# A change to a kernel

A Trainium2 kernel in raw Bass. Each change is traced through the code before it is run; then its result is given, and at the end why.

## The inputs

From the reference program:

~~~python
kernel_name = 'mk_audio_tower_d1_tok_audfeat512_r4_58e2a1'
~~~

The reference program's inputs, by name, type and shape:

~~~text
x: float32 [64, 750, 2]
L0_tok_W: float32 [256, 128]
L0_tok_b: float32 [128]
L0_tok_gamma: float32 [128]
L0_tok_beta: float32 [128]
L0_attn_W_dq: float32 [128, 64]
L0_attn_W_uq: float32 [64, 128]
L0_attn_W_qr: float32 [64, 16]
L0_attn_W_dkv: float32 [128, 85]
L0_attn_W_ukv: float32 [85, 256]
L0_attn_W_kr: float32 [128, 16]
L0_attn_W_o: float32 [128, 128]
L0_attn_q_ln_g: float32 [64]
L0_attn_q_ln_b: float32 [64]
L0_attn_kv_ln_g: float32 [85]
L0_attn_kv_ln_b: float32 [85]
L0_ffn_Wuz: float32 [256, 128]
L0_ffn_buz: float32 [256]
L0_ffn_Wwz: float32 [256, 256]
L0_ffn_bwz: float32 [256]
L0_ffn_Wur: float32 [256, 128]
L0_ffn_bur: float32 [256]
L0_ffn_Wwr: float32 [256, 256]
L0_ffn_bwr: float32 [256]
L0_ffn_Wu: float32 [256, 128]
L0_ffn_bu: float32 [256]
L0_ffn_Ww: float32 [256, 256]
L0_ffn_bw: float32 [256]
L0_ffn_Wo: float32 [128, 256]
L0_ffn_bo: float32 [128]
~~~

## The kernel

This version passes the check below. Parts that the changes do not touch are left out, as marked.

~~~python
from contextlib import ExitStack
import numpy as np
import concourse.bass as bass
from concourse import mybir
F32 = mybir.dt.float32
BF16 = mybir.dt.bfloat16
ALU = mybir.AluOpType
ACT = mybir.ActivationFunctionType
AX_X = mybir.AxisListType.X
B = 64
T = 10
NT = T // 2
D = 128
PATCH = 256
HEADS, DH, R = 8, 16, 2
HD = DH + R
DQ, DKV = D // 2, 2 * D // 3
H = 256
KC = H // 128
SCALE = float(HD) ** -0.5
LOWEST = float(np.finfo(np.float32).min)
EPS_TOK, EPS = 1e-3, 1e-5
TOKW = 0
WDOWN = TOKW + 2 * D
WKR = WDOWN + DQ + DKV
WOUT = WKR + HEADS * R
PACK_A = WOUT + D
WX = 0
WH = WX + 3 * H
WO = WH + 3 * KC * H
BIAS_X = WO + KC * D
BIAS_H = BIAS_X + 3 * KC
PACK_G = BIAS_H + 3 * KC
RG, ZG, CG = range(3)
UPQ = D + HEADS * R + 2 * HEADS * R
ROT = UPQ - D
LATENT = DQ + DKV
GROUPS = [[0], [1, 2], [3, 4]]
GROUP_STAGES = ("proj", "norm_tok", "norm_pre", "x_norm_turn", "down", "norm_down", "down_turn", "up_q")
PART = 3
def parts(j):
    S = 2 * j + 2
    n = -(-S // PART)
    return [(S * i // n, S * (i + 1) // n) for i in range(n)]
def attention(j):
    S = 2 * j + 2
    out = []
    for i, (a, b) in enumerate(parts(j)):
        out.append((("prod", j, i), 0.07 + 0.15 * (b - a), False))
        out.append((("reduce", j, i), 0.07 + 0.15 * (b - a), False))
    out.append((("softmax", j), 0.2 + 0.02 * S, False))
    out.append((("weigh", j), 0.2, True))
    for m in range(2):
        out.append((("mix", j, m), 0.07 + 0.067 * S, m == 0))
    out.append((("mix_norm", j), 0.2, False))
    out.append((("mix_turn", j), 0.0, True))
    out.append((("attn_out", j), 0.0, True))
    out.append((("stats_gru", j), 0.3, True))
    out.append((("norm_gru", j), 0.32, True))
    out.append((("gru_in_turn", j), 0.0, True))
    return out
def order():
    o = [("x_turn", 0)]
    lag = 1
    for n, s in enumerate(GROUP_STAGES):
        o.append((s, 0))
        if n == 0:
            o.append(("x_turn", 1))
        if n >= lag:
            o.append((GROUP_STAGES[n - lag], 1))
    o += [("up_kv", 0)]
    rest = [(s, 1) for s in GROUP_STAGES[len(GROUP_STAGES) - lag:]] + [("up_kv", 1), ("up_kv", 2)]
    rest += [(s, 2) for s in GROUP_STAGES]
    for stage, _, behind in attention(0):
        if behind and rest:
            o.append(rest.pop(0))
        o.append(stage)
    later = [(s, 0.3, True) for s in rest] + [(("up_kv", j), 0.0, False) for j in (3, 4)]
    later = attention(1) + later
    for j in range(2, NT):
        later += attention(j)
    later.reverse()
    def slot(budget):
        first = True
        while later and budget > 0:
            stage, cost, behind = later[-1]
            if behind and not first:
                break
            later.pop()
            o.append(stage)
            budget -= cost
            first = False
    for j in range(NT):
        while any(st == ("gru_in_turn", j) for st, _, _ in later):
            slot(1e9)
        o.append(("gru_x", j))
        for t in (2 * j, 2 * j + 1):
            o.append(("gru_reset", t))
            slot(0.8)
            o.append(("gru_update", t))
            o.append(("gru_candidate", t))
            slot(1.0)
        o.append(("out", j))
    return o
ORDER = order()
KEEP = (8, {})
def audio_tower(nc, x, pack_a, pack_q, pack_kv, rows, pack_g, rope, out):
    with ExitStack() as ctx:
        def sb(name, shape, dt=F32):
            return ctx.enter_context(nc.sbuf_tensor(name, shape, dt))
        def bank(name):
            return ctx.enter_context(nc.psum_tensor(name, [128, 512], F32))
        def sem(name):
            return ctx.enter_context(nc.semaphore(name))
# ... lines 115 to 120 left out
        row_b = sb("row_b", [1, 2 * D])
        gamma_b = sb("gamma_b", [128, 2 * D])
        cs = sb("cs", [128, NT, 2, ROT])
        ident = sb("ident", [128, 128])
        ones = sb("ones", [1, 128])
# ... lines 126 to 130 left out
        hn = sb("hn", [128, NT, D])
        hg = sb("hg", [128, NT, D])
        h1 = sb("h1", [128, NT, D])
        xn = sb("xn", [128, NT, D])
# ... lines 135 to 137 left out
        cn = sb("cn", [128, NT, LATENT])
# ... lines 139 to 145 left out
        prod = sb("prod", [128, T, HEADS, HD])
# ... lines 147 to 152 left out
        prod_v = sb("prod_v", [128, T, HEADS, DH])
# ... lines 154 to 157 left out
        xg = sb("xg", [128, NT, D])
        xgT = sb("xgT", [128, T, B])
        stats = sb("stats", [128, NT, 5, 6])
        mv = sb("mv", [128, NT, 5, 2])
        ve = sb("ve", [128, 5, NT])
        rstd = sb("rstd", [128, 5, NT])
        hs = sb("hs", [128, KC, T, B])
        tr = sb("tr", [128, KC, B])
        tz = sb("tz", [128, KC, B])
        tc = sb("tc", [128, KC, B])
# ... lines 168 to 170 left out
        ot = sb("ot", [128, NT, D])
        o = sb("o", [128, NT, D])
        turn_ps = bank("turn_ps")
        mm_ps = bank("mm_ps")
        kv_ps = bank("kv_ps")
        res_ps = bank("res_ps")
# ... lines 177 to 183 left out
        s_gamma = sem("s_gamma")
# ... lines 185 to 195 left out
        NORMS = ("tok", "pre", "down", "gru")
        s_stats = {n: sem(f"s_stats_{n}") for n in NORMS}
        s_mv = {n: sem(f"s_mv_{n}") for n in NORMS}
        s_ve = {n: sem(f"s_ve_{n}") for n in NORMS}
        s_rstd = {n: sem(f"s_rstd_{n}") for n in NORMS}
        s_hn = sem("s_hn")
        s_hg = sem("s_hg")
        s_h1 = sem("s_h1")
        s_xn = sem("s_xn")
# ... lines 205 to 207 left out
        s_down = sem("s_down")
        s_cn = sem("s_cn")
# ... lines 210 to 215 left out
        s_q_plain = sem("s_q_plain")
        s_rot_parts = sem("s_rot_parts")
        s_q_rot = sem("s_q_rot")
        s_k_rot = sem("s_k_rot")
        s_k = sem("s_k")
        s_v = sem("s_v")
        s_prod = sem("s_prod")
        s_sc = sem("s_sc")
        s_masked = sem("s_masked")
        s_mx = sem("s_mx")
        s_scm = sem("s_scm")
        s_p = sem("s_p")
        s_den = sem("s_den")
        s_rden = sem("s_rden")
        s_prod_v = sem("s_prod_v")
        s_mixed = sem("s_mixed")
# ... lines 232 to 235 left out
        s_h2h = sem("s_h2h")
        s_xg = sem("s_xg")
# ... lines 238 to 250 left out
        s_ot = sem("s_ot")
        s_o = sem("s_o")
        s_stored = sem("s_stored")
        block = ctx.enter_context(nc.Block())
        def w_x(g, m):
            return w_g[:, WX + g * H + m * 128:WX + g * H + (m + 1) * 128]
        def w_h(g, kc, m):
            at = (g * KC + kc) * H + m * 128
            return w_hs[:, at:at + 128]
        def w_o(kc):
            at = 3 * KC * H + kc * D
            return w_hs[:, at:at + D]
        def r_cols(m, t):
            return rz_ps[m][:, (t % 2) * B:(t % 2 + 1) * B]
        def z_cols(m, t):
            return rz_ps[m][:, (2 + t % 2) * B:(3 + t % 2) * B]
        def c_cols(m, t):
            return c_ps[m][:, (t % 2) * B:(t % 2 + 1) * B]
        def parts_done(j):
            return sum(len(parts(i)) for i in range(j))
        def tiles_done(g):
            return GROUPS[g][-1] + 1
        @block.sync
        def _(sp):
            sp.dma_start(x_sb[:, :], x[:, 0:(T + 1) * D]).then_inc(s_x, 16)
            sp.dma_start(gamma_b[:, :], rows[1:2, :].broadcast_to([128, 2 * D])).then_inc(s_gamma, 16)
            sp.dma_start(w_kv[:, :], pack_kv).then_inc(s_wkv, 16)
            sp.dma_start(w_g[:, :], pack_g).then_inc(s_wg, 16)
            for stage, j, *_ in ORDER:
                if stage == "out":
                    sp.wait_ge(s_o, j + 1)
                    for par in range(2):
                        sp.dma_start(out[:, 2 * j + par, :], o[par * B:(par + 1) * B, j, :]).then_inc(s_stored, 16)
            sp.wait_ge(s_stored, 16 * T)
        @block.gpsimd
        def _(pool):
            nc.gpsimd.memset(warm[:, :], 0.0).then_inc(s_warm, 1)
            nc.gpsimd.memset(ident[:, :], 0.0).then_inc(s_const, 1)
            nc.gpsimd.memset(ones[:, :], 1.0).then_inc(s_const, 1)
            nc.gpsimd.memset(minus_half[:, :], -0.5).then_inc(s_const, 1)
            pool.wait_ge(s_const, 3)
            nc.gpsimd.affine_select(out=ident[:, :], in_=ident[:, :], compare_op=ALU.not_equal, fill=1.0, base=0,
                                    pattern=[[-1, 128]], channel_multiplier=1).then_inc(s_ident, 1)
            def group_power(name, at, n, g, eps):
                a, b = GROUPS[g][0], GROUPS[g][-1] + 1
                pool.wait_ge(s_mv[name], n * b)
                nc.gpsimd.tensor_scalar(ve[:, at:at + n, a:b], mv[:, a:b, at:at + n, 1].rearrange("p j n -> p n j"),
                                        1.0, eps, ALU.mult, ALU.add).then_inc(s_ve[name], 1)
                pool.wait_ge(s_ve[name], g + 1)
                half = minus_half[:, 0:n * (b - a)].rearrange("p (n j) -> p n j", n=n)
                nc.gpsimd.tensor_tensor(rstd[:, at:at + n, a:b], ve[:, at:at + n, a:b], half,
                                        ALU.pow).then_inc(s_rstd[name], 1)
            for stage, j, *_ in ORDER:
                a, b = (GROUPS[j][0], GROUPS[j][-1] + 1) if stage in GROUP_STAGES else (j, j + 1)
                if stage == "norm_tok":
                    group_power("tok", 0, 1, j, EPS_TOK)
                if stage == "norm_pre":
                    group_power("pre", 1, 1, j, EPS)
                if stage == "norm_down":
                    group_power("down", 2, 2, j, EPS)
                    if j == 0:
                        pool.wait_ge(s_wg, 16)
                        nc.gpsimd.tensor_scalar(w_hs[:, 0:2 * KC * H], w_g[:, WH:WH + 2 * KC * H], 0.5, 1.0,
                                                ALU.mult, ALU.mult).then_inc(s_scaled, 1)
                        nc.gpsimd.tensor_scalar(w_hs[:, 2 * KC * H:3 * KC * H],
                                                w_g[:, WH + 2 * KC * H:WH + 3 * KC * H], 0.25, 1.0,
                                                ALU.mult, ALU.mult).then_inc(s_scaled, 1)
                        nc.gpsimd.tensor_scalar(w_hs[:, 3 * KC * H:], w_g[:, WO:WO + KC * D], 0.5, 1.0,
                                                ALU.mult, ALU.mult).then_inc(s_scaled, 1)
                if stage == "up_q":
                    pool.wait_ge(s_rot, j + 1)
                    if j == 0:
                        pool.wait_ge(s_rope, 16)
                    nc.gpsimd.tensor_tensor(rot_cos[:, a:b, :], rot[:, a:b, :], cs[:, a:b, 0, :], ALU.mult) \
                        .then_inc(s_rot_parts, 1)
# ... lines 326 to 329 left out
                    for r in range(R):
                        nc.gpsimd.tensor_tensor(dst[:, :, :, r], rots[:, :, :, 1 - r], sins[:, :, :, r], ALU.mult) \
                            .then_inc(s_rot_parts, 1)
                    pool.wait_ge(s_rot_parts, 3 * (j + 1))
                    qr = HEADS * R
                    for i in range(a, b):
                        cos_i, sin_i = rot_cos[:, i, :], rot_sin[:, i, :]
                        nc.gpsimd.tensor_tensor(q[:, i, :, DH:HD], cos_i[:, 0:qr].rearrange("p (h r) -> p h r", r=R),
                                                sin_i[:, 0:qr].rearrange("p (h r) -> p h r", r=R), ALU.add) \
                            .then_inc(s_q_rot, 1)
                        nc.gpsimd.tensor_tensor(k[:, 2 * i:2 * i + 2, :, DH:HD],
                                                cos_i[:, qr:].rearrange("p (s h r) -> p s h r", s=2, r=R),
                                                sin_i[:, qr:].rearrange("p (s h r) -> p s h r", s=2, r=R), ALU.add) \
                            .then_inc(s_k_rot, 1)
                if stage == "weigh":
                    pool.wait_ge(s_p, j + 1)
                    pool.wait_ge(s_v, j + 1)
                    if j:
                        pool.wait_ge(s_mixed, 2 * j)
                    S = 2 * j + 2
                    vs = v[:, 0:S, :, :].rearrange("p s h d -> p (s h) d")
                    ps = p[:, 0:S, :].rearrange("p s h -> p (s h)").unsqueeze(2)
                    nc.gpsimd.tensor_tensor(prod_v[:, 0:S, :, :].rearrange("p s h d -> p (s h) d"), vs,
                                            ps.broadcast_to([128, S * HEADS, DH]), ALU.mult).then_inc(s_prod_v, 1)
                if stage == "stats_gru":
                    pool.wait_ge(s_mv["gru"], j + 1)
                    nc.gpsimd.tensor_scalar(ve[:, 4, j:j + 1], mv[:, j, 4, 1:2], 1.0, EPS, ALU.mult, ALU.add) \
                        .then_inc(s_ve["gru"], 1)
                    pool.wait_ge(s_ve["gru"], j + 1)
                    nc.gpsimd.tensor_tensor(rstd[:, 4, j:j + 1], ve[:, 4, j:j + 1], minus_half[:, 0:1], ALU.pow) \
                        .then_inc(s_rstd["gru"], 1)
        @block.scalar
        def _(act):
            act.dma_start(w_a[:, :], pack_a).then_inc(s_wa, 16)
            act.dma_start(row_b[:, :], rows[0:1, :]).then_inc(s_rows, 16)
            act.dma_start(w_q[:, :], pack_q).then_inc(s_wq, 16)
            act.dma_start(cs[:, :, :, :], rope).then_inc(s_rope, 16)
            act.wait_ge(s_warm, 1)
            nc.scalar.activation(warm[:, :], warm[:, :], ACT.Tanh)
            for stage, j, *_ in ORDER:
                a, b = (GROUPS[j][0], GROUPS[j][-1] + 1) if stage in GROUP_STAGES else (j, j + 1)
                n = b - a
                if stage == "x_turn":
                    act.wait_ge(s_xT_ps, j + 1)
                    if j == 0:
                        nc.scalar.copy(xT[:, 0:3 * B], turn_ps[:, 0:3 * B]).then_inc(s_xT, 1)
                    else:
                        nc.scalar.copy(xT[:, 3 * B:], kv_ps[:, 0:(T - 2) * B]).then_inc(s_xT, 1)
                if stage == "x_norm_turn":
                    act.wait_ge(s_xnT_ps, j + 1)
                    nc.scalar.copy(xnT[:, a:b, :].rearrange("p j c -> p (j c)"), turn_ps[:, 0:n * D]).then_inc(s_xnT, 1)
                    nc.scalar.copy(xnT2[:, a:b, :, :].rearrange("p j s (e b) -> p (j s) e b", e=2),
                                   turn_ps[:, 0:n * D].rearrange("p (s b) -> p s b", b=B).unsqueeze(2)
                                   .broadcast_to([128, 2 * n, 2, B])).then_inc(s_xnT2, 1)
                if stage == "down_turn":
                    act.wait_ge(s_cT_ps, j + 1)
                    if j == 0:
                        act.wait_ge(s_wq, 16)
                        act.wait_ge(s_wkv, 16)
                    nc.scalar.activation(cqT[:, a:b, :].rearrange("p j c -> p (j c)"), turn_ps[0:DQ, 0:n * D],
                                         ACT.Identity, bias=w_q[:, D + HEADS * R + 1:D + HEADS * R + 2],
                                         scale=w_q[:, D + HEADS * R:D + HEADS * R + 1]).then_inc(s_cqT, 1)
                    nc.scalar.activation(ckvT[:, a:b, :, :].rearrange("p j s (e b) -> p (j s) e b", e=2),
                                         turn_ps[0:DKV, n * D:2 * n * D].rearrange("p (s b) -> p s b", b=B)
# ... lines 394 to 408 left out
                if stage == "softmax":
# ... lines 410 to 413 left out
                    S = 2 * j + 2
# ... lines 415 to 421 left out
                if stage == "gru_in_turn":
                    act.wait_ge(s_xgT_ps, j + 1)
                    nc.scalar.copy(xgT[:, 2 * j:2 * j + 2, :],
                                   turn_ps[:, 0:D].rearrange("p (s b) -> p s b", s=2)).then_inc(s_xgT, 1)
                t = j
                if stage == "gru_reset" and t:
                    for m in range(KC):
                        act.wait_ge(s_r_ps[m], t)
                        nc.scalar.activation(tr[:, m, :], r_cols(m, t), ACT.Tanh, scale=0.5,
                                             bias=half_bias[:, m:m + 1]).then_inc(s_tr[m], 1)
                if stage == "gru_update":
                    if t == 0:
                        act.wait_ge(s_hbias, 2)
                    for m in range(KC):
                        act.wait_ge(s_z_ps[m], t + 1)
                        nc.scalar.activation(tz[:, m, :], z_cols(m, t), ACT.Tanh, scale=0.5,
                                             bias=half_bias[:, KC + m:KC + m + 1]).then_inc(s_tz[m], 1)
                if stage == "gru_candidate":
                    for m in range(KC):
                        act.wait_ge(s_c_ps[m], t + 1)
                        nc.scalar.activation(tc[:, m, :], c_cols(m, t), ACT.Tanh,
                                             bias=half_bias[:, 2 * KC + m:2 * KC + m + 1]).then_inc(s_tc[m], 1)
                if stage == "out":
                    act.wait_ge(s_out_ps, j + 1)
                    nc.scalar.activation(ot[:, j, :], res_ps[:, 0:D], ACT.Tanh, scale=0.5).then_inc(s_ot, 1)
        @block.vector
        def _(dve):
            nc.vector.memset(zeros[:, :], 0.0).then_inc(s_zeros, 1)
            stats_done = {n: 0 for n in NORMS}
            def moments(name, rows_):
                for j, at, src in rows_:
                    nc.vector.bn_stats(stats[:, j, at, :], src).then_inc(s_stats[name], 1)
                for j, at, src in rows_:
                    stats_done[name] += 1
                    dve.wait_ge(s_stats[name], stats_done[name])
                    nc.vector.bn_aggr(mv[:, j, at, :], stats[:, j, at, :]).then_inc(s_mv[name], 1)
            def normed(dst, src, j, at):
                return nc.vector.tensor_scalar(dst, src, mv[:, j, at, 0:1], rstd[:, at, j:j + 1], ALU.subtract,
                                               ALU.mult)
            for stage, j, *part in ORDER:
                a, b = (GROUPS[j][0], GROUPS[j][-1] + 1) if stage in GROUP_STAGES else (j, j + 1)
                n = b - a
                if stage == "norm_tok":
                    dve.wait_ge(s_proj, j + 1)
                    moments("tok", [(a + i, 0, mm_ps[:, i * D:(i + 1) * D]) for i in range(n)])
                    dve.wait_ge(s_rstd["tok"], j + 1)
                    for i in range(n):
                        normed(hn[:, a + i, :], mm_ps[:, i * D:(i + 1) * D], a + i, 0).then_inc(s_hn, 1)
                    dve.wait_ge(s_hn, b)
                    if j == 0:
                        dve.wait_ge(s_gamma, 16)
                    gains = gamma_b[:, 0:D].unsqueeze(1).broadcast_to([128, n, D])
                    shifts = gamma_b[:, D:2 * D].unsqueeze(1).broadcast_to([128, n, D])
                    nc.vector.tensor_tensor(hg[:, a:b, :], hn[:, a:b, :], gains, ALU.mult).then_inc(s_hg, 1)
                    dve.wait_ge(s_hg, j + 1)
                    nc.vector.tensor_tensor(h1[:, a:b, :], hg[:, a:b, :], shifts, ALU.add).then_inc(s_h1, 1)
                if stage == "norm_pre":
                    dve.wait_ge(s_h1, j + 1)
                    moments("pre", [(i, 1, h1[:, i, :]) for i in range(a, b)])
                    dve.wait_ge(s_rstd["pre"], j + 1)
                    for i in range(a, b):
                        normed(xn[:, i, :], h1[:, i, :], i, 1).then_inc(s_xn, 1)
                if stage == "norm_down":
                    dve.wait_ge(s_down, j + 1)
                    at = [(a + i, s, kv_ps[:, i * LATENT + c:i * LATENT + d])
                          for i in range(n) for s, c, d in ((2, 0, DQ), (3, DQ, LATENT))]
                    moments("down", at)
                    dve.wait_ge(s_rstd["down"], j + 1)
                    for i, s, src in at:
                        dst = cn[:, i, 0:DQ] if s == 2 else cn[:, i, DQ:LATENT]
                        normed(dst, src, i, s).then_inc(s_cn, 1)
                S = 2 * j + 2
                if stage == "prod":
                    lo, hi = parts(j)[part[0]]
                    if part[0] == 0:
                        dve.wait_ge(s_q_rot, j + 1)
                        dve.wait_ge(s_q_plain, j + 1)
                        dve.wait_ge(s_k_rot, j + 1)
                        dve.wait_ge(s_k, j + 1)
                    flat = "p s h d -> p s (h d)"
                    qj = q[:, j:j + 1, :, :].rearrange(flat).broadcast_to([128, hi - lo, HEADS * HD])
                    nc.vector.tensor_tensor(prod[:, lo:hi, :, :].rearrange(flat), k[:, lo:hi, :, :].rearrange(flat),
                                            qj, ALU.mult).then_inc(s_prod, 1)
                if stage == "reduce":
                    lo, hi = parts(j)[part[0]]
                    dve.wait_ge(s_prod, parts_done(j) + part[0] + 1)
                    nc.vector.tensor_reduce(sc[:, lo:hi, :], prod[:, lo:hi, :, :], AX_X, ALU.add).then_inc(s_sc, 1)
                if stage == "softmax":
                    dve.wait_ge(s_sc, parts_done(j + 1))
                    nc.vector.memset(sc[0:B, S - 1, :], LOWEST).then_inc(s_masked, 1)
                    dve.wait_ge(s_masked, j + 1)
                    nc.vector.tensor_reduce(mx[:, :], sc[:, 0:S, :].rearrange("p s h -> p h s"), AX_X, ALU.max) \
                        .then_inc(s_mx, 1)
                    dve.wait_ge(s_mx, j + 1)
                    if j:
                        dve.wait_ge(s_p, j)
                    nc.vector.tensor_tensor(scm[:, 0:S, :], sc[:, 0:S, :],
                                            mx[:, :].unsqueeze(1).broadcast_to([128, S, HEADS]), ALU.subtract) \
                        .then_inc(s_scm, 1)
                if stage == "weigh":
                    dve.wait_ge(s_p, j + 1)
                    nc.vector.tensor_reduce(den[:, :], p[:, 0:S, :].rearrange("p s h -> p h s"), AX_X, ALU.add) \
                        .then_inc(s_den, 1)
                    dve.wait_ge(s_den, j + 1)
                    nc.vector.reciprocal(rden[:, :], den[:, :]).then_inc(s_rden, 1)
                if stage == "mix":
                    dve.wait_ge(s_prod_v, j + 1)
                    half = slice(part[0] * (D // 2), (part[0] + 1) * (D // 2))
                    nc.vector.tensor_reduce(mixed[:, half],
                                            prod_v[:, 0:S, :, :].rearrange("p s h d -> p (h d) s")[:, half, :], AX_X,
                                            ALU.add).then_inc(s_mixed, 1)
                if stage == "mix_norm":
                    dve.wait_ge(s_mixed, 2 * (j + 1))
                    dve.wait_ge(s_rden, j + 1)
                    nc.vector.tensor_tensor(on[:, j, :].rearrange("p (h d) -> p h d", h=HEADS),
# ... lines 537 to 541 left out
                    moments("gru", [(j, 4, res_ps[:, 0:D])])
                if stage == "norm_gru":
                    dve.wait_ge(s_rstd["gru"], j + 1)
                    dve.wait_ge(s_h2h, j + 1)
                    normed(xg[:, j, :], res_ps[:, 0:D], j, 4).then_inc(s_xg, 1)
                t = j
                if stage == "gru_reset":
                    if t == 0:
                        dve.wait_ge(s_wg, 16)
                        nc.vector.tensor_tensor(half_bias[:, :], w_g[:, BIAS_X:BIAS_X + 3 * KC],
                                                w_g[:, BIAS_H:BIAS_H + 3 * KC], ALU.add).then_inc(s_hbias, 1)
                        dve.wait_ge(s_hbias, 1)
                        nc.vector.tensor_scalar(half_bias[:, 0:2 * KC], half_bias[:, 0:2 * KC], 0.5, None,
                                                ALU.mult).then_inc(s_hbias, 1)
                    for m in range(KC) if t else ():
                        dve.wait_ge(s_tr[m], t)
# ... lines 558 to 586 left out
        def _(pe):
            turn_read, mm_read, kv_read, res_read = [], [], [], []
            def wait_for(read):
                for s, n in read:
                    pe.wait_ge(s, n)
            def keep_clock(n):
                for _ in range(n):
                    nc.tensor.matmul(c_ps[1][:, :], zeros[:, 0:128], zeros[:, :], start=True, stop=True)
# ... lines 595 to 598 left out
            for stage, j, *_ in ORDER:
# ... lines 600 to 723 left out
                if stage == "gru_update":
                    if t % 2 == 0:
                        both = xgT[:, t:t + 2, :].rearrange("p s b -> p (s b)")
                        for m in range(KC):
# ... lines 728 to 731 left out
                            if t == 0:
                                mm.then_inc(s_c_ps[m], 1)
                    for m in range(KC) if t else ():
                        pe.wait_ge(s_tr[m], t)
                        for kc in range(KC):
                            mm = nc.tensor.matmul(z_cols(m, t), w_h(ZG, kc, m), hs[:, kc, t - 1, :],
                                                  start=False, stop=(kc == KC - 1), skip_group_check=True)
                        mm.then_inc(s_z_ps[m], 1)
                if stage == "gru_candidate" and t:
                    for kc in range(KC):
                        pe.wait_ge(s_rh[kc], t)
                        for m in range(KC):
                            mm = nc.tensor.matmul(c_cols(m, t), w_h(CG, kc, m), rh[:, kc, :], start=False,
                                                  stop=(kc == KC - 1), skip_group_check=True)
                            if kc == KC - 1:
                                mm.then_inc(s_c_ps[m], 1)
                if stage == "out":
                    wait_for(res_read)
                    nc.tensor.matmul(res_ps[:, 0:D], ones[:, :], row_b[:, D:2 * D], start=True, stop=False)
                    for kc in range(KC):
                        pe.wait_ge(s_hs[kc], 2 * j + 2)
                        both = hs[:, kc, 2 * j:2 * j + 2, :].rearrange("p s b -> p (s b)")
                        mm = nc.tensor.matmul(res_ps[:, 0:D], both, w_o(kc), start=False, stop=(kc == KC - 1))
                    mm.then_inc(s_out_ps, 1)
                    res_read = [(s_ot, j + 1)]
def kernel(**inputs):
    import concourse.bacc as bacc
    from concourse.bass_utils import run_bass_kernel_spmd
    a = {n: np.asarray(w) for n, w in inputs.items()}
    def chunks(w):
        return w.reshape(-1, 128, w.shape[1]).transpose(1, 0, 2).reshape(128, -1)
    f, g = "L0_attn_", "L0_ffn_"
    pack_a = np.concatenate([chunks(a["L0_tok_W"]), a[f + "W_dq"], a[f + "W_dkv"], a[f + "W_kr"], a[f + "W_o"].T], 1)
    pack_q = np.concatenate([a[f + "W_uq"], a[f + "W_qr"], a[f + "q_ln_g"][:, None],
                             a[f + "q_ln_b"][:, None]], 1)
    pack_kv = np.concatenate([a[f + "W_ukv"], a[f + "kv_ln_g"][:, None], a[f + "kv_ln_b"][:, None]], 1)
    rows = np.stack([np.concatenate([a["L0_tok_b"], a[g + "bo"]]),
                     np.concatenate([a["L0_tok_gamma"], a["L0_tok_beta"]])])
    pack_g = np.concatenate([a[g + n].T for n in ("Wur", "Wuz", "Wu")] +
                            [chunks(a[g + n].T) for n in ("Wwr", "Wwz", "Ww", "Wo")] +
                            [chunks(a[g + n][:, None]) for n in ("bur", "buz", "bu", "bwr", "bwz", "bw")], 1)
    time = np.arange(T, dtype=np.float32)
    cos = np.repeat(np.cos(time)[:, None], HEADS * R, 1)
    sin = np.sin(time)[:, None] * np.tile(np.array([-1, 1], np.float32), HEADS)
    rot = np.stack([cos, sin], 1).reshape(NT, 2, 2, HEADS * R).astype(np.float32)
    query = np.repeat(rot.transpose(1, 0, 2, 3), B, 0)[:, :, :, None]
    keys = np.broadcast_to(rot.transpose(0, 2, 1, 3)[None], (128, NT, 2, 2, HEADS * R))
    rope = np.concatenate([query, keys], 3).reshape(128, NT, 2, ROT)
    arrays = {"x": a["x"].reshape(B, -1), "pack_a": pack_a, "pack_q": pack_q, "pack_kv": pack_kv, "rows": rows,
              "pack_g": pack_g, "rope": rope}
    arrays = {n: np.ascontiguousarray(w) for n, w in arrays.items()}
    nc = bacc.Bacc("TRN2", target_bir_lowering=False, num_devices=1)
    args = [nc.dram_tensor(n, w.shape, mybir.dt.from_np(w.dtype), kind="ExternalInput").ap() for n, w in arrays.items()]
    out = nc.dram_tensor("out", (B, T, D), F32, kind="ExternalOutput").ap()
    audio_tower(nc, *args, out)
    r = run_bass_kernel_spmd(nc, [arrays], core_ids=[0])
    return r.results[0]["out"]
~~~

## The check

Each version is built for the chip and then run in the instruction-level simulator with its race detector on. The run must end, and the outputs must be finite and agree with the reference within bounds. A version can fail by a data race, a semaphore race, a deadlock, NaN or inf, wrong values, a read of memory that it has not written, or a refusal by the build. The simulator fills memory that was never written with NaN and refuses most reads of bytes that still belong to an earlier tile.

## Change 1, to the kernel above

~~~diff
--- before.py
+++ after.py
@@ -36,7 +36,8 @@
 ROT = UPQ - D
 LATENT = DQ + DKV
 GROUPS = [[0], [1, 2], [3, 4]]
-GROUP_STAGES = ("proj", "norm_tok", "norm_pre", "x_norm_turn", "down", "norm_down", "down_turn", "up_q")
+GROUP_STAGES = ("proj", "stats_tok", "norm_tok", "stats_pre", "norm_pre", "x_norm_turn", "down", "stats_down",
+                "norm_down", "down_turn", "up_q")
 PART = 3
 def parts(j):
     S = 2 * j + 2
@@ -44,10 +45,13 @@
     return [(S * i // n, S * (i + 1) // n) for i in range(n)]
 def attention(j):
     S = 2 * j + 2
-    out = []
-    for i, (a, b) in enumerate(parts(j)):
-        out.append((("prod", j, i), 0.07 + 0.15 * (b - a), False))
-        out.append((("reduce", j, i), 0.07 + 0.15 * (b - a), False))
+    n = len(parts(j))
+    size = lambda i: parts(j)[i][1] - parts(j)[i][0]
+    out = [(("prod", j, 0), 0.0, False)] if n > 1 else [(("prod", j, 0), 0.4, False)]
+    for i in range(1, n):
+        out.append((("prod", j, i), 0.07 + 0.15 * size(i), False))
+        out.append((("reduce", j, i), 0.07 + 0.15 * size(i), False))
+    out.append((("reduce", j, 0), 0.07 + 0.15 * size(0), False))
     out.append((("softmax", j), 0.2 + 0.02 * S, False))
     out.append((("weigh", j), 0.2, True))
     for m in range(2):
@@ -56,39 +60,43 @@
     out.append((("mix_turn", j), 0.0, True))
     out.append((("attn_out", j), 0.0, True))
     out.append((("stats_gru", j), 0.3, True))
-    out.append((("norm_gru", j), 0.32, True))
+    out.append((("norm_gru", j), 0.1, True))
     out.append((("gru_in_turn", j), 0.0, True))
     return out
 def order():
-    o = [("x_turn", 0)]
-    lag = 1
-    for n, s in enumerate(GROUP_STAGES):
-        o.append((s, 0))
-        if n == 0:
-            o.append(("x_turn", 1))
-        if n >= lag:
-            o.append((GROUP_STAGES[n - lag], 1))
-    o += [("up_kv", 0)]
-    rest = [(s, 1) for s in GROUP_STAGES[len(GROUP_STAGES) - lag:]] + [("up_kv", 1), ("up_kv", 2)]
-    rest += [(s, 2) for s in GROUP_STAGES]
-    for stage, _, behind in attention(0):
-        if behind and rest:
-            o.append(rest.pop(0))
+    o = [("x_turn", 0), ("proj", 0), ("x_turn", 1), ("stats_tok", 0), ("proj", 1), ("norm_tok", 0),
+         ("stats_pre", 0), ("stats_tok", 1), ("norm_pre", 0), ("x_norm_turn", 0), ("norm_tok", 1), ("down", 0),
+         ("stats_down", 0), ("stats_pre", 1), ("norm_down", 0), ("down_turn", 0), ("norm_pre", 1), ("up_q", 0),
+         ("up_kv", 0), ("x_norm_turn", 1), ("down", 1)]
+    gaps = {("reduce", 0, 0): [("stats_down", 1)], ("softmax", 0): [("norm_down", 1)],
+            ("mix_norm", 0): [("down_turn", 1)], ("attn_out", 0): [("up_q", 1), ("proj", 2)],
+            ("stats_gru", 0): [("stats_tok", 2)],
+            ("norm_gru", 0): [("norm_tok", 2), ("up_kv", 1)], ("gru_in_turn", 0): [("up_kv", 2)]}
+    for stage, _, _ in attention(0):
         o.append(stage)
-    later = [(s, 0.3, True) for s in rest] + [(("up_kv", j), 0.0, False) for j in (3, 4)]
-    later = attention(1) + later
-    for j in range(2, NT):
+        o += gaps.get(stage, [])
+    cost = {"stats_tok": 0.5, "norm_tok": 0.1, "stats_pre": 0.5, "norm_pre": 0.1, "stats_down": 0.9,
+            "norm_down": 0.2}
+    third = [((s, 2), cost.get(s, 0.0), True) for s in GROUP_STAGES[3:]] + [(("up_kv", j), 0.0, True) for j in (3, 4)]
+    second = attention(1) + attention(2)
+    later = []
+    while second or third:
+        later += second[:2]
+        second = second[2:]
+        if third:
+            later.append(third.pop(0)[:2] + (False,))
+    for j in range(3, NT):
         later += attention(j)
     later.reverse()
     def slot(budget):
         first = True
         while later and budget > 0:
-            stage, cost, behind = later[-1]
+            stage, took, behind = later[-1]
             if behind and not first:
                 break
             later.pop()
             o.append(stage)
-            budget -= cost
+            budget -= took
             first = False
     for j in range(NT):
         while any(st == ("gru_in_turn", j) for st, _, _ in later):
@@ -96,12 +104,14 @@
         o.append(("gru_x", j))
         for t in (2 * j, 2 * j + 1):
             o.append(("gru_reset", t))
-            slot(0.8)
+            slot(SLOTS[0])
             o.append(("gru_update", t))
+            slot(SLOTS[1])
             o.append(("gru_candidate", t))
-            slot(1.0)
+            slot(SLOTS[2])
         o.append(("out", j))
     return o
+SLOTS = (0.5, 0.5, 1.0)
 ORDER = order()
 KEEP = (8, {})
 def audio_tower(nc, x, pack_a, pack_q, pack_kv, rows, pack_g, rope, out):
@@ -161,6 +171,7 @@
         mv = sb("mv", [128, NT, 5, 2])
         ve = sb("ve", [128, 5, NT])
         rstd = sb("rstd", [128, 5, NT])
+        shift = sb("shift", [128, 5, NT])
         hs = sb("hs", [128, KC, T, B])
         tr = sb("tr", [128, KC, B])
         tz = sb("tz", [128, KC, B])
@@ -198,6 +209,7 @@
         s_mv = {n: sem(f"s_mv_{n}") for n in NORMS}
         s_ve = {n: sem(f"s_ve_{n}") for n in NORMS}
         s_rstd = {n: sem(f"s_rstd_{n}") for n in NORMS}
+        s_shift = {n: sem(f"s_shift_{n}") for n in NORMS}
         s_hn = sem("s_hn")
         s_hg = sem("s_hg")
         s_h1 = sem("s_h1")
@@ -220,6 +232,7 @@
         s_k = sem("s_k")
         s_v = sem("s_v")
         s_prod = sem("s_prod")
+        s_prod_pool = sem("s_prod_pool")
         s_sc = sem("s_sc")
         s_masked = sem("s_masked")
         s_mx = sem("s_mx")
@@ -270,6 +283,35 @@
             return sum(len(parts(i)) for i in range(j))
         def tiles_done(g):
             return GROUPS[g][-1] + 1
+        def affine_tok(eng, nc_eng, g):
+            a, b = GROUPS[g][0], tiles_done(g)
+            gains = gamma_b[:, 0:D].unsqueeze(1).broadcast_to([128, b - a, D])
+            shifts = gamma_b[:, D:2 * D].unsqueeze(1).broadcast_to([128, b - a, D])
+            eng.wait_ge(s_hn, b)
+            eng.wait_ge(s_gamma, 16)
+            nc_eng.tensor_tensor(hg[:, a:b, :], hn[:, a:b, :], gains, ALU.mult).then_inc(s_hg, 1)
+            eng.wait_ge(s_hg, g + 1)
+            nc_eng.tensor_tensor(h1[:, a:b, :], hg[:, a:b, :], shifts, ALU.add).then_inc(s_h1, 1)
+        def query_key_products(eng, nc_eng, j, i):
+            lo, hi = parts(j)[i]
+            eng.wait_ge(s_q_rot, j + 1)
+            eng.wait_ge(s_q_plain, j + 1)
+            eng.wait_ge(s_k_rot, j + 1)
+            eng.wait_ge(s_k, j + 1)
+            flat = "p s h d -> p s (h d)"
+            queries = q[:, j:j + 1, :, :].rearrange(flat).broadcast_to([128, hi - lo, HEADS * HD])
+            return nc_eng.tensor_tensor(prod[:, lo:hi, :, :].rearrange(flat), k[:, lo:hi, :, :].rearrange(flat),
+                                        queries, ALU.mult)
+        def weighted_values(eng, nc_eng, j):
+            S = 2 * j + 2
+            eng.wait_ge(s_p, j + 1)
+            eng.wait_ge(s_v, j + 1)
+            if j:
+                eng.wait_ge(s_mixed, 2 * j)
+            weights = p[:, 0:S, :].rearrange("p s h -> p (s h)").unsqueeze(2).broadcast_to([128, S * HEADS, DH])
+            nc_eng.tensor_tensor(prod_v[:, 0:S, :, :].rearrange("p s h d -> p (s h) d"),
+                                 v[:, 0:S, :, :].rearrange("p s h d -> p (s h) d"), weights, ALU.mult) \
+                .then_inc(s_prod_v, 1)
         @block.sync
         def _(sp):
             sp.dma_start(x_sb[:, :], x[:, 0:(T + 1) * D]).then_inc(s_x, 16)
@@ -300,14 +342,17 @@
                 half = minus_half[:, 0:n * (b - a)].rearrange("p (n j) -> p n j", n=n)
                 nc.gpsimd.tensor_tensor(rstd[:, at:at + n, a:b], ve[:, at:at + n, a:b], half,
                                         ALU.pow).then_inc(s_rstd[name], 1)
-            for stage, j, *_ in ORDER:
+            for stage, j, *part in ORDER:
                 a, b = (GROUPS[j][0], GROUPS[j][-1] + 1) if stage in GROUP_STAGES else (j, j + 1)
-                if stage == "norm_tok":
+                if stage == "stats_tok":
                     group_power("tok", 0, 1, j, EPS_TOK)
-                if stage == "norm_pre":
+                if stage == "stats_pre":
                     group_power("pre", 1, 1, j, EPS)
-                if stage == "norm_down":
+                if stage == "stats_down":
                     group_power("down", 2, 2, j, EPS)
+                if stage == "norm_tok" and j == len(GROUPS) - 1:
+                    affine_tok(pool, nc.gpsimd, j)
+                if stage == "up_q":
                     if j == 0:
                         pool.wait_ge(s_wg, 16)
                         nc.gpsimd.tensor_scalar(w_hs[:, 0:2 * KC * H], w_g[:, WH:WH + 2 * KC * H], 0.5, 1.0,
@@ -317,7 +362,6 @@
                                                 ALU.mult, ALU.mult).then_inc(s_scaled, 1)
                         nc.gpsimd.tensor_scalar(w_hs[:, 3 * KC * H:], w_g[:, WO:WO + KC * D], 0.5, 1.0,
                                                 ALU.mult, ALU.mult).then_inc(s_scaled, 1)
-                if stage == "up_q":
                     pool.wait_ge(s_rot, j + 1)
                     if j == 0:
                         pool.wait_ge(s_rope, 16)
@@ -341,16 +385,11 @@
                                                 cos_i[:, qr:].rearrange("p (s h r) -> p s h r", s=2, r=R),
                                                 sin_i[:, qr:].rearrange("p (s h r) -> p s h r", s=2, r=R), ALU.add) \
                             .then_inc(s_k_rot, 1)
-                if stage == "weigh":
-                    pool.wait_ge(s_p, j + 1)
-                    pool.wait_ge(s_v, j + 1)
-                    if j:
-                        pool.wait_ge(s_mixed, 2 * j)
-                    S = 2 * j + 2
-                    vs = v[:, 0:S, :, :].rearrange("p s h d -> p (s h) d")
-                    ps = p[:, 0:S, :].rearrange("p s h -> p (s h)").unsqueeze(2)
-                    nc.gpsimd.tensor_tensor(prod_v[:, 0:S, :, :].rearrange("p s h d -> p (s h) d"), vs,
-                                            ps.broadcast_to([128, S * HEADS, DH]), ALU.mult).then_inc(s_prod_v, 1)
+                if stage == "prod" and len(parts(j)) > 1 and part[0] == 0:
+                    pool.wait_ge(s_sc, parts_done(j))
+                    query_key_products(pool, nc.gpsimd, j, 0).then_inc(s_prod_pool, 1)
+                if stage == "weigh" and j:
+                    weighted_values(pool, nc.gpsimd, j)
                 if stage == "stats_gru":
                     pool.wait_ge(s_mv["gru"], j + 1)
                     nc.gpsimd.tensor_scalar(ve[:, 4, j:j + 1], mv[:, j, 4, 1:2], 1.0, EPS, ALU.mult, ALU.add) \
@@ -366,9 +405,29 @@
             act.dma_start(cs[:, :, :, :], rope).then_inc(s_rope, 16)
             act.wait_ge(s_warm, 1)
             nc.scalar.activation(warm[:, :], warm[:, :], ACT.Tanh)
+            def shifted(dst, src, j, at):
+                return nc.scalar.activation(dst, src, ACT.Identity, bias=shift[:, at, j:j + 1],
+                                            scale=rstd[:, at, j:j + 1])
             for stage, j, *_ in ORDER:
                 a, b = (GROUPS[j][0], GROUPS[j][-1] + 1) if stage in GROUP_STAGES else (j, j + 1)
                 n = b - a
+                if stage == "norm_tok" and j:
+                    act.wait_ge(s_shift["tok"], j)
+                    for i in range(n):
+                        shifted(hn[:, a + i, :], mm_ps[:, i * D:(i + 1) * D], a + i, 0).then_inc(s_hn, 1)
+                if stage == "norm_pre" and j:
+                    act.wait_ge(s_shift["pre"], j)
+                    for i in range(a, b):
+                        shifted(xn[:, i, :], h1[:, i, :], i, 1).then_inc(s_xn, 1)
+                if stage == "norm_down" and j:
+                    act.wait_ge(s_shift["down"], j)
+                    for i in range(n):
+                        for s, c, d in ((2, 0, DQ), (3, DQ, LATENT)):
+                            shifted(cn[:, a + i, c:d], kv_ps[:, i * LATENT + c:i * LATENT + d], a + i, s) \
+                                .then_inc(s_cn, 1)
+                if stage == "norm_gru" and j:
+                    act.wait_ge(s_shift["gru"], j)
+                    shifted(xg[:, j, :], res_ps[:, 0:D], j, 4).then_inc(s_xg, 1)
                 if stage == "x_turn":
                     act.wait_ge(s_xT_ps, j + 1)
                     if j == 0:
@@ -443,7 +502,7 @@
                                              bias=half_bias[:, 2 * KC + m:2 * KC + m + 1]).then_inc(s_tc[m], 1)
                 if stage == "out":
                     act.wait_ge(s_out_ps, j + 1)
-                    nc.scalar.activation(ot[:, j, :], res_ps[:, 0:D], ACT.Tanh, scale=0.5).then_inc(s_ot, 1)
+                    nc.scalar.activation(ot[:, j, :], mm_ps[:, 0:D], ACT.Tanh, scale=0.5).then_inc(s_ot, 1)
         @block.vector
         def _(dve):
             nc.vector.memset(zeros[:, :], 0.0).then_inc(s_zeros, 1)
@@ -458,53 +517,51 @@
             def normed(dst, src, j, at):
                 return nc.vector.tensor_scalar(dst, src, mv[:, j, at, 0:1], rstd[:, at, j:j + 1], ALU.subtract,
                                                ALU.mult)
+            def shifts(name, a, b, at, n):
+                if a:
+                    nc.vector.scalar_tensor_tensor(out=shift[:, at:at + n, a:b],
+                                                   in0=mv[:, a:b, at:at + n, 0].rearrange("p j n -> p n j"),
+                                                   scalar=-1.0, in1=rstd[:, at:at + n, a:b], op0=ALU.mult,
+                                                   op1=ALU.mult).then_inc(s_shift[name], 1)
             for stage, j, *part in ORDER:
                 a, b = (GROUPS[j][0], GROUPS[j][-1] + 1) if stage in GROUP_STAGES else (j, j + 1)
                 n = b - a
-                if stage == "norm_tok":
+                if stage == "stats_tok":
                     dve.wait_ge(s_proj, j + 1)
                     moments("tok", [(a + i, 0, mm_ps[:, i * D:(i + 1) * D]) for i in range(n)])
+                if stage == "norm_tok":
                     dve.wait_ge(s_rstd["tok"], j + 1)
-                    for i in range(n):
-                        normed(hn[:, a + i, :], mm_ps[:, i * D:(i + 1) * D], a + i, 0).then_inc(s_hn, 1)
-                    dve.wait_ge(s_hn, b)
-                    if j == 0:
-                        dve.wait_ge(s_gamma, 16)
-                    gains = gamma_b[:, 0:D].unsqueeze(1).broadcast_to([128, n, D])
-                    shifts = gamma_b[:, D:2 * D].unsqueeze(1).broadcast_to([128, n, D])
-                    nc.vector.tensor_tensor(hg[:, a:b, :], hn[:, a:b, :], gains, ALU.mult).then_inc(s_hg, 1)
-                    dve.wait_ge(s_hg, j + 1)
-                    nc.vector.tensor_tensor(h1[:, a:b, :], hg[:, a:b, :], shifts, ALU.add).then_inc(s_h1, 1)
-                if stage == "norm_pre":
+                    if j == 0:
+                        normed(hn[:, 0, :], mm_ps[:, 0:D], 0, 0).then_inc(s_hn, 1)
+                    shifts("tok", a, b, 0, 1)
+                    if j < len(GROUPS) - 1:
+                        affine_tok(dve, nc.vector, j)
+                if stage == "stats_pre":
                     dve.wait_ge(s_h1, j + 1)
                     moments("pre", [(i, 1, h1[:, i, :]) for i in range(a, b)])
+                if stage == "norm_pre":
                     dve.wait_ge(s_rstd["pre"], j + 1)
-                    for i in range(a, b):
-                        normed(xn[:, i, :], h1[:, i, :], i, 1).then_inc(s_xn, 1)
+                    if j == 0:
+                        normed(xn[:, 0, :], h1[:, 0, :], 0, 1).then_inc(s_xn, 1)
+                    shifts("pre", a, b, 1, 1)
+                if stage == "stats_down":
+                    dve.wait_ge(s_down, j + 1)
+                    moments("down", [(a + i, s, kv_ps[:, i * LATENT + c:i * LATENT + d])
+                                     for i in range(n) for s, c, d in ((2, 0, DQ), (3, DQ, LATENT))])
                 if stage == "norm_down":
-                    dve.wait_ge(s_down, j + 1)
-                    at = [(a + i, s, kv_ps[:, i * LATENT + c:i * LATENT + d])
-                          for i in range(n) for s, c, d in ((2, 0, DQ), (3, DQ, LATENT))]
-                    moments("down", at)
                     dve.wait_ge(s_rstd["down"], j + 1)
-                    for i, s, src in at:
-                        dst = cn[:, i, 0:DQ] if s == 2 else cn[:, i, DQ:LATENT]
-                        normed(dst, src, i, s).then_inc(s_cn, 1)
+                    for s, c, d in ((2, 0, DQ), (3, DQ, LATENT)) if j == 0 else ():
+                        normed(cn[:, 0, c:d], kv_ps[:, c:d], 0, s).then_inc(s_cn, 1)
+                    shifts("down", a, b, 2, 2)
                 S = 2 * j + 2
-                if stage == "prod":
-                    lo, hi = parts(j)[part[0]]
-                    if part[0] == 0:
-                        dve.wait_ge(s_q_rot, j + 1)
-                        dve.wait_ge(s_q_plain, j + 1)
-                        dve.wait_ge(s_k_rot, j + 1)
-                        dve.wait_ge(s_k, j + 1)
-                    flat = "p s h d -> p s (h d)"
-                    qj = q[:, j:j + 1, :, :].rearrange(flat).broadcast_to([128, hi - lo, HEADS * HD])
-                    nc.vector.tensor_tensor(prod[:, lo:hi, :, :].rearrange(flat), k[:, lo:hi, :, :].rearrange(flat),
-                                            qj, ALU.mult).then_inc(s_prod, 1)
+                if stage == "prod" and (len(parts(j)) == 1 or part[0]):
+                    query_key_products(dve, nc.vector, j, part[0]).then_inc(s_prod, 1)
                 if stage == "reduce":
                     lo, hi = parts(j)[part[0]]
-                    dve.wait_ge(s_prod, parts_done(j) + part[0] + 1)
+                    if len(parts(j)) > 1 and part[0] == 0:
+                        dve.wait_ge(s_prod_pool, j)
+                    else:
+                        dve.wait_ge(s_prod, max(parts_done(j) - j, 0) + max(part[0], 1) + (j > 0))
                     nc.vector.tensor_reduce(sc[:, lo:hi, :], prod[:, lo:hi, :, :], AX_X, ALU.add).then_inc(s_sc, 1)
                 if stage == "softmax":
                     dve.wait_ge(s_sc, parts_done(j + 1))
@@ -519,6 +576,8 @@
                                             mx[:, :].unsqueeze(1).broadcast_to([128, S, HEADS]), ALU.subtract) \
                         .then_inc(s_scm, 1)
                 if stage == "weigh":
+                    if j == 0:
+                        weighted_values(dve, nc.vector, j)
                     dve.wait_ge(s_p, j + 1)
                     nc.vector.tensor_reduce(den[:, :], p[:, 0:S, :].rearrange("p s h -> p h s"), AX_X, ALU.add) \
                         .then_inc(s_den, 1)
@@ -542,8 +601,10 @@
                     moments("gru", [(j, 4, res_ps[:, 0:D])])
                 if stage == "norm_gru":
                     dve.wait_ge(s_rstd["gru"], j + 1)
-                    dve.wait_ge(s_h2h, j + 1)
-                    normed(xg[:, j, :], res_ps[:, 0:D], j, 4).then_inc(s_xg, 1)
+                    if j == 0:
+                        dve.wait_ge(s_h2h, j + 1)
+                        normed(xg[:, j, :], res_ps[:, 0:D], j, 4).then_inc(s_xg, 1)
+                    shifts("gru", a, b, 4, 1)
                 t = j
                 if stage == "gru_reset":
                     if t == 0:
@@ -746,14 +807,14 @@
                             if kc == KC - 1:
                                 mm.then_inc(s_c_ps[m], 1)
                 if stage == "out":
-                    wait_for(res_read)
-                    nc.tensor.matmul(res_ps[:, 0:D], ones[:, :], row_b[:, D:2 * D], start=True, stop=False)
+                    wait_for(mm_read)
+                    nc.tensor.matmul(mm_ps[:, 0:D], ones[:, :], row_b[:, D:2 * D], start=True, stop=False)
                     for kc in range(KC):
                         pe.wait_ge(s_hs[kc], 2 * j + 2)
                         both = hs[:, kc, 2 * j:2 * j + 2, :].rearrange("p s b -> p (s b)")
-                        mm = nc.tensor.matmul(res_ps[:, 0:D], both, w_o(kc), start=False, stop=(kc == KC - 1))
+                        mm = nc.tensor.matmul(mm_ps[:, 0:D], both, w_o(kc), start=False, stop=(kc == KC - 1))
                     mm.then_inc(s_out_ps, 1)
-                    res_read = [(s_ot, j + 1)]
+                    mm_read = [(s_ot, j + 1)]
 def kernel(**inputs):
     import concourse.bacc as bacc
     from concourse.bass_utils import run_bass_kernel_spmd
~~~

### Trace

1. The hunks, in order:
   - Stage list: `stats_tok`, `stats_pre` and `stats_down` are split off from their norm stages.
   - `attention`: reduce of part 0 moves after the other parts, and costs change.
   - `order`: an explicit prologue, a `gaps` table, a 2:1 interleave and a third slot per step.
   - Buffers and semaphores: `shift` (5·5·4 = 100 bytes per partition), `s_shift`, `s_prod_pool`.
   - Helpers: `affine_tok`, `query_key_products`, `weighted_values`.
   - GpSimd: powers move to the stats stages, weight scaling moves to `up_q`, it takes the group 2 affine and product part 0 for j≥1, and keeps the weighting only for j≥1.
   - ScalarE: writes `hn`, `xn`, `cn`, `xg` for all but the first group or tile, and reads `mm_ps` in `out`.
   - VectorE: statistics separated, `shifts` added, `s_prod` thresholds rewritten, `s_h2h` wait kept only at j=0.
   - TensorE: `out` moves from `res_ps` to `mm_ps`, with `mm_read`.

2. Do the product counts match? `parts` gives S=2: 1 part; S=4: (0,2),(2,4); S=6: (0,3),(3,6); S=8: (0,2),(2,5),(5,8); S=10: (0,2),(2,5),(5,7),(7,10). So `parts_done` is 0,1,3,5,8,12. VectorE increments `s_prod` 1,1,1,2,3 times, totalling 1,2,3,5,8. The wait `max(parts_done(j) - j, 0) + max(part[0], 1) + (j > 0)` yields: j=0: 1; j=1: 0+1+1=2; j=2: 1+1+1=3; j=3: 2+1+1=4, then 5; j=4: 4+1+1=6, 7, 8. All are exact. `s_prod_pool` rises once for each of j=1..4, and reduce part 0 waits for j. Exact.

3. Is `prod` reused safely across engines? GpSimd at j=2 writes slots 0..2, where slot 2 was written by VectorE at j=1. `pool.wait_ge(s_sc, parts_done(j))` waits for 3, all j=1 reductions. VectorE at j=3 writes 2..4, overlapping GpSimd's slot 2 of j=2; it has already passed `dve.wait_ge(s_prod_pool, 2)` in reduce(2,0). Closed. The helper waits for `s_q_rot`, `s_q_plain`, `s_k_rot` and `s_k` on each engine, including GpSimd's own rotary writes, so the reads of `q` and `k` are ordered after those writes.

4. Does the prologue create a cycle? `proj 1` is before `norm_tok 0`, while both projections use `mm_ps`. The unseen `mm_read` presumably waits for `s_hn` ≥ 1. VectorE produces that in `norm_tok 0`, after `stats_tok 0`, needing GpSimd's `s_rstd["tok"]` ≥ 1 and, of TensorE's counts, only `s_proj` ≥ 1. VectorE asks for `s_proj` ≥ 2 only in `stats_tok 1`, later in its queue. No cycle. `down 1` follows `norm_down 0`, and `proj 2` follows `up_q 1`.

5. Are dependencies in order later? Attention 1 and 2 give 28 entries; `third` has 8 stages plus two `up_kv`, so 10. Taking one after every two uses them all after 20 entries. Therefore `up_q 2` and `up_kv 3,4` precede `prod(3,0)`. `norm_tok 2` is in the gap after `norm_gru 0`, before `stats_pre 2`. `up_kv 1,2` are also placed before attention 1. The extra slot after `gru_update` inserts whole stages in the same list for every engine; each visible wait names an earlier list entry or the same entry's producer.

6. Are the shift values written before ScalarE reads them? `shifts` skips a=0. Groups 1 and 2 raise `s_shift` to 1 and 2, and ScalarE waits for j. For gru, tiles 1..4 raise it to 1..4, again matching j. VectorE waits for `s_rstd` first; GpSimd reached that after `s_mv`, so both `mv` and `rstd` are complete. Shapes for down are [128,2,b-a] on output, rearranged `mv` and `rstd`. All operands are SBUF fp32 at partition 0. The result is x·rstd − mean·rstd, equal to the former normalization.

7. Can counters shared by engines be met by the wrong increment?
   - `s_hn`: VectorE makes 1, and waits for it in `affine_tok` before issuing the group 1 shift; ScalarE makes 2..5.
   - `s_xn`: the group 1 shift follows `stats_down 0`, whose `s_down` depends on the turned `xn` tile 0.
   - `s_cn`: the group 1 shift follows `down 1`, which reuses `kv_ps` after the reads by group 0.
   - `s_hg`, `s_h1`: GpSimd's group 2 work waits for `s_hn` ≥ 5, downstream of VectorE's group 2 shift; VectorE had already waited for `s_hg` ≥ 2 and, in `stats_pre 1`, `s_h1` ≥ 2.
   - `s_prod_v`: GpSimd at j=1 waits for `s_mixed` ≥ 2, downstream of VectorE's first `prod_v`.
   - `s_xg`: tile 1 statistics come through the next use of `res_ps`, after tile 0 was read.

   All close, with the unseen TensorE read lists for bank reuse.

8. Do ScalarE and VectorE read one PSUM bank at once? The Trainium skill's PSUM page says even two reads from different engines on one bank and quadrant collide. For `mm_ps`, `kv_ps` and `res_ps`, ScalarE's shifted read waits for `s_shift`, which follows `bn_aggr` and therefore `bn_stats`. For groups after the first VectorE no longer reads the bank in the norm stage. Closed.

9. Does dropping `dve.wait_ge(s_h2h, j + 1)` for j≥1 expose anything? It kept VectorE's `res_ps` read behind the `h2h` read, and VectorE no longer makes that read. The `h2h` instruction is in left-out lines, so its exact stage is not printed. If ScalarE issues it in `stats_gru`, the Trainium skill's statement that ScalarE is strict FIFO places it before `xg`. If it sat in `norm_gru` below the new block, `s_xg` would no longer cover it; the printed lines do not decide this. A later VectorE use of `h2h` would be behind `s_ot`, far down ScalarE's queue.

10. Does `out` in `mm_ps` meet other users? `wait_for(mm_read)` guards the overwrite, the matmul opens with `start=True`, ScalarE reads after `s_out_ps`, and `mm_read = [(s_ot, j + 1)]` guards the next `out` or any later `mm_ps` user. The group 2 projection and `norm_tok 2` both precede the first `out`. `res_ps` loses only the reader that moved. Closed.

11. Other moved work: weight scaling still waits for `s_wg` and increments `s_scaled` three times, before the recurrence. The operands of GpSimd's new calls, `hn`, `gamma_b`, `hg`, `h1`, `q`, `k` and `prod`, are all SBUF, so its lack of PSUM access is not violated. `weighted_values` waits for `s_p` and `s_v` on VectorE at j=0, and `mix` then waits for `s_prod_v` ≥ 1.

12. No printed fault remains. The riskiest new access is ScalarE's `res_ps` read for `xg`, closed against VectorE by `act.wait_ge(s_shift["gru"], j)`; the remaining uncertainty is the unprinted `h2h` placement and bank read lists. The forecast is a pass.

Verdict before the run: it passes the check (chance of passing: 77 in 100).

### Result

The version passed the check.

## Why change 1 passed

A near version deadlocked:

~~~text
DeadlockException: Deadlock detected!
simulate(): machine quiescent with 10 timeline(s) still parked — deadlock:
  Core 0: ACT waits for PE, PE waits for ACT.
  Core 0: ACT is stuck at I-369 (Activation, kernel.py:504): s_out_ps (Sem196) is 1 and must be >= 2. PE I-1197 (Matmult, kernel.py:814) would add 1, but comes 3 instructions after I-1192, where PE is stuck; 3 more instructions would add to it.
  Core 0: PE is stuck at I-1192 (EventSemaphore, just before kernel.py:810): s_xg (Sem174) is 2 and must be >= 3. ACT I-371 (Activation, kernel.py:408) would add 1, but comes 1 instruction after I-369, where ACT is stuck; 2 more instructions would add to it.
[cut]
~~~

From that version to this one:

~~~diff
--- before.py
+++ after.py
@@ -70,6 +70,7 @@
          ("up_kv", 0), ("x_norm_turn", 1), ("down", 1)]
     gaps = {("reduce", 0, 0): [("stats_down", 1)], ("softmax", 0): [("norm_down", 1)],
-            ("mix_norm", 0): [("down_turn", 1)], ("attn_out", 0): [("up_q", 1)],
-            ("norm_gru", 0): [("up_kv", 1)], ("gru_in_turn", 0): [("up_kv", 2)]}
+            ("mix_norm", 0): [("down_turn", 1)], ("attn_out", 0): [("up_q", 1), ("proj", 2)],
+            ("stats_gru", 0): [("stats_tok", 2)],
+            ("norm_gru", 0): [("norm_tok", 2), ("up_kv", 1)], ("gru_in_turn", 0): [("up_kv", 2)]}
     for stage, _, _ in attention(0):
         o.append(stage)
@@ -77,5 +78,5 @@
     cost = {"stats_tok": 0.5, "norm_tok": 0.1, "stats_pre": 0.5, "norm_pre": 0.1, "stats_down": 0.9,
             "norm_down": 0.2}
-    third = [((s, 2), cost.get(s, 0.0), True) for s in GROUP_STAGES] + [(("up_kv", j), 0.0, True) for j in (3, 4)]
+    third = [((s, 2), cost.get(s, 0.0), True) for s in GROUP_STAGES[3:]] + [(("up_kv", j), 0.0, True) for j in (3, 4)]
     second = attention(1) + attention(2)
     later = []
@@ -502,5 +503,5 @@
                 if stage == "out":
                     act.wait_ge(s_out_ps, j + 1)
-                    nc.scalar.activation(ot[:, j, :], res_ps[:, 0:D], ACT.Tanh, scale=0.5).then_inc(s_ot, 1)
+                    nc.scalar.activation(ot[:, j, :], mm_ps[:, 0:D], ACT.Tanh, scale=0.5).then_inc(s_ot, 1)
         @block.vector
         def _(dve):
@@ -807,12 +808,12 @@
                                 mm.then_inc(s_c_ps[m], 1)
                 if stage == "out":
-                    wait_for(res_read)
-                    nc.tensor.matmul(res_ps[:, 0:D], ones[:, :], row_b[:, D:2 * D], start=True, stop=False)
+                    wait_for(mm_read)
+                    nc.tensor.matmul(mm_ps[:, 0:D], ones[:, :], row_b[:, D:2 * D], start=True, stop=False)
                     for kc in range(KC):
                         pe.wait_ge(s_hs[kc], 2 * j + 2)
                         both = hs[:, kc, 2 * j:2 * j + 2, :].rearrange("p s b -> p (s b)")
-                        mm = nc.tensor.matmul(res_ps[:, 0:D], both, w_o(kc), start=False, stop=(kc == KC - 1))
+                        mm = nc.tensor.matmul(mm_ps[:, 0:D], both, w_o(kc), start=False, stop=(kc == KC - 1))
                     mm.then_inc(s_out_ps, 1)
-                    res_read = [(s_ot, j + 1)]
+                    mm_read = [(s_ot, j + 1)]
 def kernel(**inputs):
     import concourse.bacc as bacc
~~~

The easiest place to break was the bank used by `out`, because ORDER interleaves attention stages with the recurrence.

In the near version TensorE's `out` began with `wait_for(res_read)` on `res_ps`. The message shows it needing `s_xg` >= 3, the ScalarE read of tile 2. ScalarE had `out` 1 (I-369) ahead of that read (I-371) and needed `s_out_ps` >= 2, which only the blocked matmuls would give. So `norm_gru` 2 stood after `out` 1 in ORDER. That `attn_out` 2 stood before `out` 1 is inferred from the wait that `out` 1 carried; the TensorE lines for `attn_out` are left out.

Now `out` does `wait_for(mm_read)` and writes `mm_ps`, so that split no longer matters. The new bank is safe only if none of its readers stands after an `out` whose projection stands before it. `("proj", 2)` and `("norm_tok", 2)` are in `gaps`, inside attention 0, and `GROUP_STAGES[3:]` keeps them out of `later`. All normalizing reads of `mm_ps` thus precede `out` 0. After that, in the printed lines, `mm_read = [(s_ot, j + 1)]` names the previous `out`; whether a left-out TensorE stage also uses the bank is not shown.

The rule comes from code and message: with in-order queues, a bank's next writer must not wait for a read queued behind that writer's own consumer. Moving the bank without the early group 2 stages was not run.

The trace in hindsight. The forecast was right. Step 10 decided it: "The group 2 projection and `norm_tok 2` both precede the first `out`" is the true condition, but it was used for overwrites; the cycle across `out` was never tested, and step 12 named the `xg` read as riskiest instead. Step 10 also says "`res_ps` loses only the reader that moved": it also loses the three matmul writes of each `out` (one for the bias row and `KC` = 2 more) and their wait. The counts in steps 2, 3, 5 and 7 recount correctly. Steps 4, 7 and 9 rested on left-out TensorE or `h2h` lines; step 9 left the `h2h` placement open. The pass settles those doubts for this order in the simulator, not on a chip.

To carry over. When a stage order is interleaved across in-order engines and a PSUM bank is shared, check for each writer that the reads it waits for stand earlier in every queue than the consumer of its own result.
